# Early partial row sums for the first GNN layer: reloading stored count tiles during the main tile loop

A Trainium2 kernel in raw Bass, reviewed for correctness before it was run.

## The reference

~~~python
import numpy as np
import jax
import jax.numpy as jnp
def _softmax(x, axis=-1):
    return jax.nn.softmax(x, axis=axis)
def _gelu(x):
    return jax.nn.gelu(x, approximate=True)
def _silu(x):
    return jax.nn.silu(x)
def _sigmoid(x):
    return jax.nn.sigmoid(x)
def _layernorm(x, axis=-1, eps=1e-05):
    m = jnp.mean(x, axis=axis, keepdims=True)
    v = jnp.var(x, axis=axis, keepdims=True)
    return (x - m) / jnp.sqrt(v + eps)
def _scatter_add(tgt, idx, src, axis=0):
    return tgt.at[idx].add(src)
def _segment_sum(src, seg, n):
    return jax.ops.segment_sum(src, seg, n)
kernel_name = 'mk_gnn_resnorm_d2_gnn_r8_638852'
def setup_inputs(seed: int=0):
    np.random.seed(seed)
    _w = jnp.asarray
    def _rec_inputs():
        import jax
        import jax.numpy as jnp
        _gk = jax.random.key(seed)
        x = -0.000202 + 1 * jax.random.normal(jax.random.fold_in(_gk, 1), (6250, 128), jnp.float32)
        src = jax.random.randint(jax.random.fold_in(_gk, 2), (200000,), 0, 6250, jnp.int32)
        dst = jax.random.randint(jax.random.fold_in(_gk, 3), (200000,), 0, 6250, jnp.int32)
        _o = jnp.argsort(dst, stable=True)
        src = src[_o]
        dst = dst[_o]
        edge_type_200 = jax.random.randint(jax.random.fold_in(_gk, 13), (200000,), 0, 200, jnp.int32)
        return (x, src, dst, edge_type_200)
    x, src, dst, edge_type_200 = _rec_inputs()
    def _L0_gnn_setup():
        import jax, jax.numpy as jnp
        import numpy as np
        N, E, D, R = (6250, 100000, 128, 200)
        key = jax.random.key(seed)
        ks = jax.random.split(key, 8)
        h = jax.random.normal(ks[0], (N, D), jnp.float32)
        emb_rel = jax.random.normal(ks[1], (R, D), jnp.float32)
        loop_weight = jax.random.normal(ks[2], (D, D), jnp.float32) * 0.05
        attn_fc_w = jax.random.normal(ks[3], (D, 3 * D), jnp.float32) * 0.05
        attn_fc2_w = jax.random.normal(ks[4], (1, D), jnp.float32) * 0.05
        src = jax.random.randint(ks[5], (E,), 0, N)
        dst = jax.random.randint(ks[6], (E,), 0, N)
        etype = jax.random.randint(ks[7], (E,), 0, R)
        return {'h': h, 'emb_rel': emb_rel, 'loop_weight': loop_weight, 'attn_fc_w': attn_fc_w, 'attn_fc2_w': attn_fc2_w, 'src': src, 'dst': dst, 'etype': etype}
    _L0_gnn_all = _L0_gnn_setup()
    _L0_gnn_in = {k: v for k, v in _L0_gnn_all.items() if k in ('emb_rel', 'loop_weight', 'attn_fc_w', 'attn_fc2_w')}
    del _L0_gnn_all
    def _L1_gnn_setup():
        import jax, jax.numpy as jnp
        import numpy as np
        N_NODES = 12500
        N_EDGES = 80000
        N_RELS = 200
        D = 128
        RRELU_SLOPE = (1.0 / 8.0 + 1.0 / 3.0) / 2.0
        def rrelu(x):
            return jnp.where(x >= 0, x, x * RRELU_SLOPE)
        def _layer(h, e_h, src, dst, iso_mask, norm, W_r, W_sl, W_el):
            self_msg = jnp.where(iso_mask[:, None], h @ W_el, h @ W_sl)
            msg = (e_h + h[src]) @ W_r
            agg = jax.ops.segment_sum(msg, dst, num_segments=h.shape[0])
            return rrelu(agg * norm + self_msg)
        key = jax.random.key(seed)
        ks = jax.random.split(key, 12)
        inp = {'ent_embed': jax.random.normal(ks[0], (N_NODES, D), dtype=jnp.float32), 'rel_embed': jax.random.normal(ks[1], (N_RELS, D), dtype=jnp.float32), 'norm': jax.random.uniform(ks[2], (N_NODES, 1), dtype=jnp.float32), 'src': jax.random.randint(ks[3], (N_EDGES,), 0, N_NODES), 'dst': jax.random.randint(ks[4], (N_EDGES,), 0, N_NODES), 'rel_id': jax.random.randint(ks[5], (N_EDGES,), 0, N_RELS)}
        scale = 1.0 / np.sqrt(D)
        for i, name in enumerate(['W_r1', 'W_sl1', 'W_el1', 'W_r2', 'W_sl2', 'W_el2']):
            inp[name] = jax.random.uniform(ks[6 + i], (D, D), dtype=jnp.float32, minval=-scale, maxval=scale)
        return inp
    _L1_gnn_all = _L1_gnn_setup()
    _L1_gnn_in = {k: v for k, v in _L1_gnn_all.items() if k in ('rel_embed', 'W_r1', 'W_sl1', 'W_el1', 'W_r2', 'W_sl2', 'W_el2')}
    del _L1_gnn_all
    return {'x': x, 'src': src, 'dst': dst, 'edge_type_200': edge_type_200, 'L0_gnn_emb_rel': _L0_gnn_in['emb_rel'], 'L0_gnn_loop_weight': _L0_gnn_in['loop_weight'], 'L0_gnn_attn_fc_w': _L0_gnn_in['attn_fc_w'], 'L0_gnn_attn_fc2_w': _L0_gnn_in['attn_fc2_w'], 'L1_gnn_rel_embed': _L1_gnn_in['rel_embed'], 'L1_gnn_W_r1': _L1_gnn_in['W_r1'], 'L1_gnn_W_sl1': _L1_gnn_in['W_sl1'], 'L1_gnn_W_el1': _L1_gnn_in['W_el1'], 'L1_gnn_W_r2': _L1_gnn_in['W_r2'], 'L1_gnn_W_sl2': _L1_gnn_in['W_sl2'], 'L1_gnn_W_el2': _L1_gnn_in['W_el2']}
def reference(x, src, dst, edge_type_200, L0_gnn_emb_rel, L0_gnn_loop_weight, L0_gnn_attn_fc_w, L0_gnn_attn_fc2_w, L1_gnn_rel_embed, L1_gnn_W_r1, L1_gnn_W_sl1, L1_gnn_W_el1, L1_gnn_W_r2, L1_gnn_W_sl2, L1_gnn_W_el2):
    import jax
    import jax.numpy as jnp
    def _L0_gnn_ref(h, emb_rel, loop_weight, attn_fc_w, attn_fc2_w, src, dst, etype):
        import jax, jax.numpy as jnp
        import numpy as np
        N, E, D, R = (6250, 100000, 128, 200)
        num_nodes = h.shape[0]
        Ws, Wd, Wr = jnp.split(attn_fc_w, 3, axis=1)
        hs = h[src]
        a = hs @ Ws.T + h[dst] @ Wd.T + emb_rel[etype] @ Wr.T
        e = jax.nn.leaky_relu((a @ attn_fc2_w.T)[:, 0], 0.01)
        m = jax.ops.segment_max(e, dst, num_segments=num_nodes)
        w = jnp.exp(e - m[dst])
        denom = jax.ops.segment_sum(w, dst, num_segments=num_nodes)
        alpha = w / denom[dst]
        agg = jax.ops.segment_sum(alpha[:, None] * hs, dst, num_segments=num_nodes)
        deg = jax.ops.segment_sum(jnp.ones_like(e), dst, num_segments=num_nodes)
        agg = jnp.where(deg[:, None] > 0, agg, h)
        return agg + h @ loop_weight
    def _L1_gnn_ref(ent_embed, rel_embed, norm, src, dst, rel_id, W_r1, W_sl1, W_el1, W_r2, W_sl2, W_el2):
        import jax, jax.numpy as jnp
        import numpy as np
        N_NODES = 12500
        N_EDGES = 80000
        N_RELS = 200
        D = 128
        RRELU_SLOPE = (1.0 / 8.0 + 1.0 / 3.0) / 2.0
        def rrelu(x):
            return jnp.where(x >= 0, x, x * RRELU_SLOPE)
        def _layer(h, e_h, src, dst, iso_mask, norm, W_r, W_sl, W_el):
            self_msg = jnp.where(iso_mask[:, None], h @ W_el, h @ W_sl)
            msg = (e_h + h[src]) @ W_r
            agg = jax.ops.segment_sum(msg, dst, num_segments=h.shape[0])
            return rrelu(agg * norm + self_msg)
        num_nodes = ent_embed.shape[0]
        e_h = rel_embed[rel_id]
        in_deg = jax.ops.segment_sum(jnp.ones_like(dst), dst, num_segments=num_nodes)
        iso_mask = in_deg == 0
        h = ent_embed
        for W_r, W_sl, W_el in [(W_r1, W_sl1, W_el1), (W_r2, W_sl2, W_el2)]:
            h = _layer(h, e_h, src, dst, iso_mask, norm, W_r, W_sl, W_el)
        return h
    deg = jnp.maximum(jax.ops.segment_sum(jnp.ones(dst.shape, jnp.float32), dst, num_segments=6250), 1.0)
    deg_isqrt = deg ** (-0.5)
    x = _layernorm(x + _L0_gnn_ref(x, L0_gnn_emb_rel, L0_gnn_loop_weight, L0_gnn_attn_fc_w, L0_gnn_attn_fc2_w, src, dst, edge_type_200), axis=-1)
    x = _layernorm(x + _L1_gnn_ref(x, L1_gnn_rel_embed, deg_isqrt[:, None], src, dst, edge_type_200, L1_gnn_W_r1, L1_gnn_W_sl1, L1_gnn_W_el1, L1_gnn_W_r2, L1_gnn_W_sl2, L1_gnn_W_el2), axis=-1)
    return x
_drawn_inputs = setup_inputs
def setup_inputs(seed=0):
    import zlib
    import numpy as np
    out = dict(_drawn_inputs(seed))
    spreads = {}
    factors = {}
    for name, (base, spread) in spreads.items():
        noise = np.random.default_rng([zlib.crc32(name.encode()), seed]).standard_normal(out[name].shape)
        drawn = base * np.exp(spread * noise) if base else spread * noise
        out[name] = jnp.asarray(drawn.astype(out[name].dtype))
    for name, factor in factors.items():
        out[name] = (out[name] * factor).astype(out[name].dtype)
    return out
~~~

## The kernel before

This version passed the check below.

Parts that the change does not touch are left out, as marked.

~~~python
from contextlib import ExitStack, contextmanager
import concourse.bass as bass
from concourse import mybir
F32 = mybir.dt.float32
BF16 = mybir.dt.bfloat16
I32 = mybir.dt.int32
I16 = mybir.dt.int16
ALU = mybir.AluOpType
ACT = mybir.ActivationFunctionType
AX = mybir.AxisListType.X
P = 128
N, D, R, E = 6250, 128, 200, 200000
R2 = R - P
TN = 125
NT = N // TN
PAIRS = NT // 2
C = 33
HC = C // 2
WIN = C * P
GRAN = 32
EP = 125
EW = E // EP
NS = EW // GRAN
HW = 132
CUTS = ((0, 112), (112, EP))
G = 5
KG = N // G
TG = TN // G
GC = 2
GW = GC * P // GRAN
GB = 128
NGB = -(-KG // GB)
KGP = NGB * GB
HI = NT
CW = G * HI
GROUPS = (4, 4, 4, 4, 3, 3, 3)
JB = max(GROUPS)
BT = len(GROUPS)
GROUP_AT = [sum(GROUPS[:j_]) for j_ in range(BT)]
BCH = JB * GC
HGR = 32
NHG = KGP // HGR
HNODES = HGR * G
XP = 25
NXP = NT // XP
QB = 4
QK = 4
QW = WIN // (QB * QK)
RING = 12
BIG = 1e30
SHIFT = 128.0
NBK = 2
RD = 4
HS = HI + 2
HH = HS // 2
ND3 = 3 * D
SLOPE = (1.0 / 8.0 + 1.0 / 3.0) / 2.0
EPS = 1e-5
NBMAX = -(-E // WIN)
PADW = -(-(NBMAX * WIN) // P) - E // P + 1
PAD = P * PADW
NODST = 16383.0
GRP = 4
NG = -(-C // GRP)
TGRP = 8
NTG = -(-C // TGRP)
L0_LINKS = 37
PIECES = []
for t_ in range(NT - 1):
    for h_ in range(t_ + 1, HI, HH):
        PIECES.append((0, t_, h_, min(h_ + HH, HI)))
LOWER = len(PIECES)
for t_ in range(NT):
    PIECES += [(1, t_, 0, HH), (1, t_, HH, HS)]
PIECES_TO = []
for m_, (k_, t_, h_, e_) in enumerate(PIECES):
    if e_ == (HI if k_ == 0 else HS):
        PIECES_TO.append(m_ + 1)
assert EP * EW == E and NS * GRAN == EW and NT * TN == N and KG * G == N and TG * G == TN and sum(GROUPS) == TG and JB <= 4
assert QB * QK * QW == WIN and QW % C == 0 and CW <= 256 and NXP * XP == NT and NBMAX * WIN <= E + PAD
SEQ = {}
# ... lines 82 to 91 left out
        SEQ["turned", 1] = len(SEQ)
        for b_ in range(NGB):
            SEQ["idx", b_] = len(SEQ)
    for j_ in range(BT):
        SEQ["cnt", t_, j_] = len(SEQ)
        if 1 <= t_ < NT - 1 and j_ == 2:
            SEQ["types", t_ + 1] = len(SEQ)
        if 1 <= t_ < NT - 1 and j_ == 3:
            SEQ["turned", t_ + 1] = len(SEQ)
class Chain:
    def __init__(self, eng, sem, passed):
        self.passed = passed
        self.eng, self.sem, self.base, self.count = eng, sem, 0, 0
    def link(self, ins):
        ins.then_inc(self.sem, 1)
        self.count += 1
        self.eng.wait_ge(self.sem, self.base + self.count)
    def link_alone(self, ins):
        self.link(ins)
        self.eng.nop().then_inc(self.passed, 1)
    @contextmanager
    def turns(self, turn, each, turns):
# ... lines 114 to 118 left out
def build(nc, x, src, dst, etype, emb_rel, loop_w, fc_w, fc2_w, rel_emb, W_r, W_sl, W_el, out):
    ctx = ExitStack()
    with ctx:
        def sb(name, shape, dt=F32):
            return ctx.enter_context(nc.sbuf_tensor(name, shape, dt))
        def sem(name):
            return ctx.enter_context(nc.semaphore(name))
        def dram(name, shape, dt):
            return nc.dram_tensor(name, shape, dt, kind="Internal").ap()
# ... lines 128 to 136 left out
        AW = 46464
# ... lines 138 to 158 left out
        ROWS_AT = at_[0]
        rows = carve([P, 2, C, HW])
        hot = carve([P, RING, P])
        HOTB_AT = at_[0]
        hotb = carve([P, C, P], BF16)
        toh = carve([P, C, R], BF16)
        LIST_AT = at_[0]
        dB = carve([P, WIN], I16)
        eB = carve([P, WIN], I16)
        tohT0 = carve([P, WIN], BF16)
        drow = carve([P, QK, QW])
        AT_AT = at_[0]
        AT = carve([P, HI, TN], BF16)
        OHM_AT = at_[0]
        ohm = carve([P, 2, BCH, CW], BF16)
        ohl = carve([P, 2, BCH, P], BF16)
        ctb = carve([P, 2, 2, TN], BF16)
        yr = carve([P, 2, D])
        hotT, tohT1 = dB.bitcast(BF16), eB.bitcast(BF16)
        here(0)
        xs = carve([P, NT, HW])
        dall = carve([P, EW], I32)
        wfc = carve([P, ND3])
        embr = carve([P, 2, D])
        relr = carve([P, 2, D])
        relT = carve([P, R])
        assert at_[0] <= 9600
        here(9600)
# ... lines 187 to 192 left out
        IDX_AT = 16000 - 2 * KGP
        SRC_AT = at_[0]
        srcl = carve([P, EW], I32)
        REC_AT = at_[0]
# ... lines 197 to 253 left out
        FS = sb("FS", [P, C])
        LS = sb("LS", [P, C])
# ... lines 256 to 261 left out
        M = sb("M", [P, C])
# ... lines 263 to 267 left out
        XY = sb("XY", [1, 2, P])
# ... lines 269 to 304 left out
        bank01 = [ctx.enter_context(nc.psum_tensor(f"bank{i}", [P, 512], F32)) for i in range(2)]
        pair = [ctx.enter_context(nc.psum_tensor(f"pair{i}", [P, 1024], F32)) for i in range(NBK)]
        bank67 = [ctx.enter_context(nc.psum_tensor(f"bank{i}", [P, 512], F32)) for i in (6, 7)]
# ... lines 308 to 313 left out
        S = {}
        spare = ("u_done th_ready th_ps cf_ready cf_ps z_ready w_ready wm acc_c fin pb ev oh hotT_ready hot_ready ct_done cte at_stored "
                 "dr_stored ld_dr dr_summed ld_wide self_used self_ps xT xTc relT_ps relT_c relW_ps relW_used deg_ps var recc_ready "
                 "recs_ready st_rec gath0 gath1 ld_w0 ld_w1 ld_xt0 ld_xt1 ld_xt2 x1_ready hT hTc nm h0 h1 r1 res_set hs_ready pd "
                 "sum_read half_done ring0 ring1 ring2 ring3 ring4 h_ready var2 rs2 o_ready").split()
        def s(name):
            if name not in S:
                S[name] = s(spare.pop()) if name.startswith("g_") else sem(name)
            return S[name]
        def seq(*key):
            return SEQ[key]
        def slot(n):
            return bank[2 + 2 * (n % NBK)]
        def group_of(n, gi):
            return bank[2 + 2 * (n % NBK) + gi // 2][:, gi % 2 * CW:(gi % 2 + 1) * CW]
        def groups_of(n, w):
            two = pair[n % NBK]
            if w == 4:
                return two[:, :].rearrange("p (b f) -> p b f", b=2)[:, :, 0:2 * CW].rearrange("p b (d h) -> p h b d", h=HI)
            return two[:, 0:2 * CW].rearrange("p (d h) -> p h d", h=HI), two[:, 512:512 + CW].rearrange("p (d h) -> p h d", h=HI)
        def every(t, k):
# ... lines 335 to 370 left out
        ROWS_STORED = 16 * 2 * NXP
        def sp_fast(sp):
            def load_lists(t):
# ... lines 374 to 376 left out
                for a, w in ((src, srcw), (dst, dstw), (etype, etw)):
                    sp.dma_start(w[:, t % 2, :], a[bass.ds(first, WIN)].rearrange("(p c) -> p c", c=C)).then_inc(s("ld_w%d" % (t % 2)), 16)
                sp.dma_start(xt[0:TN, t % 3, :], x[t * TN:(t + 1) * TN]).then_inc(s("ld_xt%d" % (t % 3)), 16)
                return first
            def load_wide(t, first):
                if t >= 1:
                    sp.wait_ge(s("pb"), seq("dr", t - 1, QK - 1) + 1)
                for a, w in ((d16, dB), (e16, eB)):
                    sp.dma_start(w[:], a[bass.ds(first, WIN)].partition_broadcast(P)).then_inc(s("ld_wide"), 16)
            def reshape_terms(t):
                sp.wait_ge(s("ev"), seq("dr", t, QK - 1) + 1)
                for b in range(QB):
                    sp.dma_start(drs[t % 2, :, b * QK * QW:(b + 1) * QK * QW], drow[GRAN * b:GRAN * b + 3].rearrange("p k w -> p (k w)"))\
# ... lines 390 to 393 left out
                sp.dma_start(drw[:], drs[t % 2].rearrange("j (p c) -> p j c", c=C)).then_inc(s("ld_dr"), 16)
            def store_counts(t):
                sp.wait_ge(s("ev"), seq("cnt", t, BT - 1) + 1)
                sp.dma_start(counts[t][:, 0:HI * TN], AT[:, :, :].rearrange("p h d -> p (h d)")).then_inc(s("at_stored"), 16)
                sp.wait_ge(s("ev"), seq("turned", t) + 1)
                sp.dma_start(counts[t][:, HI * TN:HS * TN], ctb[:, t % 2, :, :].rearrange("p h d -> p (h d)")).then_inc(s("at_stored"), 16)
            def store_x1(t):
                sp.wait_ge(s("x1_ready"), t + 1)
                sp.dma_start(x1d[t * TN:(t + 1) * TN], yr[0:TN, t % 2, :]).then_inc(s("x1_stored"), 16)
            def load_piece(m):
                k, t, h0, h1 = PIECES[m]
                sp.wait_ge(s("at_stored"), 32 * (t + 1))
                if m >= RD:
                    sp.wait_ge(s("piece_done"), m - RD + 1)
                sp.dma_start(ring[:, m % RD, 0:h1 - h0, :].rearrange("p h d -> p (h d)"), counts[t][:, h0 * TN:h1 * TN])\
                    .then_inc(s("ring%d" % (m % RD)), 16)
            sp.wait_ge(s("pad_ready"), 1)
            sp.dma_start(rec[E // GRAN:E // GRAN + 6], agg2[0:6, 0, 0:2 * GRAN]).then_inc(s("st_rec"), 16)
            f0 = load_lists(0)
# ... lines 413 to 415 left out
            load_wide(1, f1)
            reshape_terms(0)
            sp.wait_ge(s("recs_ready"), 1)
            for a, b in CUTS:
                sp.dma_start(rec[0:E // GRAN].rearrange("(p j) r -> p j r", p=EP)[a:b], recs[a:b]).then_inc(s("st_rec"), 16)
            for t in range(NT):
                if t + 2 < NT:
                    f2 = load_lists(t + 2)
                    load_wide(t + 2, f2)
                if t + 1 < NT:
                    reshape_terms(t + 1)
                else:
                    for m in range(RD):
                        load_piece(m)
                if t < NT - 1:
                    store_x1(t)
                store_counts(t)
            store_x1(NT - 1)
            for m in range(RD, len(PIECES)):
# ... lines 435 to 452 left out
        def pool_fast(pool):
# ... lines 454 to 485 left out
            for j in range(4):
                pool.wait_ge(s("out%d" % j), 16 * len(range(j, NT, 4)))
        def act_shared(act):
            for d_, s_ in ((w2[:], fc2_w.rearrange("a k -> k a")), (wfc[:], fc_w),
# ... lines 490 to 498 left out
        def act_evac(act, n, o, i):
            act.wait_ge(s("pb"), n + 1)
            act.activation(o, i, ACT.Copy).then_inc(s("ev"), 1)
        def act_fast(act):
            def terms(t):
# ... lines 504 to 511 left out
            def types(t):
                n = seq("turned", t)
                b_ = slot(n)
                act.wait_ge(s("pb"), n + 1)
                if t >= 2:
                    act.wait_ge(s("at_stored"), 32 * (t - 1))
                    act.wait_ge(s("pd0"), t - 1)
                act.activation(ctb[:, t % 2, 0, :], b_[:, 0:TN], ACT.Copy)
                act.activation(ctb[0:R2, t % 2, 1, :], b_[0:R2, P:P + TN], ACT.Copy).then_inc(s("ev"), 1)
            def batch(t, j):
                if j == 0 and t >= 1:
                    act.wait_ge(s("at_stored"), 32 * t)
                    act.wait_ge(s("pd0"), t)
                n = seq("cnt", t, j)
                d0, w = GROUP_AT[j] * G, GROUPS[j]
                if w == 4:
                    act_evac(act, n, AT[:, :, d0:d0 + w * G].rearrange("p h (b d) -> p h b d", b=2), groups_of(n, w))
                else:
                    two, one = groups_of(n, w)
                    act.wait_ge(s("pb"), n + 1)
                    act.activation(AT[:, :, d0:d0 + 2 * G], two, ACT.Copy)
                    act.activation(AT[:, :, d0 + 2 * G:d0 + 3 * G], one, ACT.Copy).then_inc(s("ev"), 1)
            def self_in(t):
                act.wait_ge(s("xT"), t + 1)
                act.activation(nT[:, 0, 0:TN], bank[1][:, 0:TN], ACT.Copy).then_inc(s("xTc"), 1)
            def roots(t):
                act.wait_ge(s("var"), t + 1)
                act.activation(nv[0:TN, 1, :], nv[0:TN, 0, :], ACT.Sqrt).then_inc(s("rs1"), 1)
            def node_t(n):
                act.wait_ge(s("hT"), n + 1)
                if n < NT:
                    act.activation(nT[:, 1, 0:TN], bank[6][:, ND3:ND3 + TN], ACT.Copy).then_inc(s("hTc"), 1)
                else:
                    act.activation(nT[:, n % 2, 0:TN], bank[n % 2][:, 0:TN], ACT.Copy).then_inc(s("hTc"), 1)
            def node_a(k, t):
                n = k * NT + t
                b_ = bank[6] if k == 0 else bank[2 + n % 2]
                act.wait_ge(s("nm"), n + 1)
                act.activation(hs[k][0:TN, t, 0:D], b_[0:TN, 2 * D:ND3], ACT.Copy).then_inc(s("h0"), 1)
                if n >= 2:
                    act.wait_ge(s("res_set"), n - 1)
                act.activation(slt[0:TN, n % 2, :], b_[0:TN, D:2 * D], ACT.Copy, scale=niso[0:TN, t:t + 1]).then_inc(s("h0"), 1)
            def node_b(k, t):
                n = k * NT + t
                act.wait_ge(s("r1"), n + 1)
                act.activation(hs[k][0:TN, t, D:2 * D], tmp[0:TN, n % 2, :], ACT.Copy).then_inc(s("h1"), 1)
            act.wait_ge(s("relT_ps"), 1)
            act.activation(relT[:], bank[2][:, 0:R], ACT.Copy).then_inc(s("relT_c"), 1)
# ... lines 560 to 563 left out
            for t in range(NT):
# ... lines 565 to 570 left out
                        batch(t, j)
                act.wait_ge(s("z_ready"), t + 1)
                act.activation(wexp[:, 0:C], z[:, 0:C], ACT.Exp).then_inc(s("w_ready"), 1)
                act.wait_ge(s("w_ready"), t + 1)
                for c in range(C):
                    n = t * C + c
                    if n >= RING:
                        act.wait_ge(s("acc_c"), n - RING + 1)
                    act.activation(hot[:, n % RING, :], hotb[:, c, :], ACT.Copy, scale=wexp[:, c:c + 1]).then_inc(s("wm"), 1)
                if t + 1 < NT:
                    terms(t + 1)
                if t == 0:
                    roots(0)
                    types_in(1)
                    types(1)
                    for b in range(NGB):
                        n = seq("idx", b)
                        act_evac(act, n, idx[:, b * GB:(b + 1) * GB, :], slot(n)[:, :].rearrange("p (m g) -> p g m", g=GB))
                    for j in range(BT):
                        batch(0, j)
                    node_t(0)
                    node_a(0, 0)
                elif t < NT - 1:
                    for j in range(3):
                        batch(t, j)
                    roots(t)
                    types_in(t + 1)
                    batch(t, 3)
                    types(t + 1)
                    for j in range(4, BT - 1):
                        batch(t, j)
                    node_t(t)
                    batch(t, BT - 1)
                    node_a(0, t)
                else:
                    roots(t)
                    node_t(t)
                    node_a(0, t)
            node_b(0, NT - 1)
            node_t(NT)
            for t in range(NT):
                if t + 1 < NT:
# ... lines 613 to 618 left out
        def pe_shared(pe):
            pe.wait_ge(s("ld_att"), 16 * 5)
            pe.matmul(bank[0][:, 0:ND3], w2[:, 0:1].broadcast_to([P, P]), wfc[:], start=True, stop=True).then_inc(s("vb_ps"), 1)
            pe.matmul(bank[1][:, 0:1], wfc[:, D:2 * D], w2[:, 0:1], start=True, stop=True).then_inc(s("vd_ps"), 1)
            pe.wait_ge(s("hist_ready"), 1)
# ... lines 624 to 631 left out
        def pe_fast(pe):
# ... lines 633 to 639 left out
            def self_out(t):
                pe.wait_ge(s("xTc"), t + 1)
                pe.matmul(bank[1][0:TN, P:P + D + 1], nT[:, 0, 0:TN], wlp[:, 0:D + 1], start=True, stop=True).then_inc(s("self_ps"), 1)
            def before(n):
                if n >= NBK:
                    pe.wait_ge(s("ev"), n - NBK + 1)
                return slot(n)
            def terms(t):
                pe.wait_ge(s("hotT_ready"), t + 1)
                for k in range(QK):
                    n = seq("dr", t, k)
                    b_ = before(n)
                    for b in range(QB):
# ... lines 653 to 656 left out
                        r = pe.matmul(o, Zr[0:R2, 1, 0:3], tohT1[0:R2, cs], start=False, stop=True)
                    r.then_inc(s("pb"), 1)
            def types_in(t):
                n = seq("types", t)
                b_ = before(n)
                pe.wait_ge(s("hot_ready"), t + 1)
                for c in range(C):
                    r = pe.matmul(b_[0:TN, 0:R], hotb[:, c, 0:TN], toh[:, c, :], start=(c == 0), stop=(c == C - 1))
                r.then_inc(s("pb"), 1)
            def types(t):
                n = seq("turned", t)
                b_ = before(n)
                pe.wait_ge(s("ev"), seq("types", t) + 1)
                pe.matmul(b_[:, 0:TN], ctd[0:TN, 0:P], identb[0:TN, 0:TN], start=True, stop=True)
                pe.matmul(b_[0:R2, P:P + TN], ctd[0:TN, P:R], identb[0:TN, 0:TN], start=True, stop=True).then_inc(s("pb"), 1)
            def degree(t):
                pe.wait_ge(s("ev"), seq("turned", t) + 1)
                o = sums[0:TN, D + 2:D + 3]
                pe.matmul(o, ctb[:, t % 2, 0, :], onesb[:, 0:1], start=True, stop=False)
                pe.matmul(o, ctb[0:R2, t % 2, 1, :], onesb[0:R2, 0:1], start=False, stop=True)
            def batch(t, j):
                pe.wait_ge(s("oh"), BT * t + j + 1)
                sl = (BT * t + j) % 2
                n = seq("cnt", t, j)
                before(n)
                for gi in range(GROUPS[j]):
                    for c in range(GC):
                        r = pe.matmul(group_of(n, gi), ohl[:, sl, gi * GC + c, :], ohm[:, sl, gi * GC + c, :],
                                      start=(c == 0), stop=(c == GC - 1))
                r.then_inc(s("pb"), 1)
            def x1_in(t):
                pe.wait_ge(s("x1_ready"), t + 1)
                if t >= 1:
                    pe.wait_ge(s("row_read"), t)
                pe.transpose(bank[6][:, ND3:ND3 + TN], yr[0:TN, t % 2, :], ident[0:TN, 0:TN]).then_inc(s("hT"), 1)
            def x1_node(t):
                pe.wait_ge(s("hTc"), t + 1)
                pe.matmul(bank[6][0:TN, 0:ND3], nT[:, 1, 0:TN], wall[:, 0, :], start=True, stop=True).then_inc(s("nm"), 1)
            def row(t):
                pe.wait_ge(s("ev"), seq("cnt", t, BT - 1) + 1)
                pe.wait_ge(s("h0"), 2 * t + 2)
                pe.wait_ge(s("hs_ready"), t + 1)
                o = bank[6][0:TN, 0:ND3]
                for h in range(t + 1):
# ... lines 701 to 708 left out
            for k in range(2):
                pe.matmul(bank[4 + k][:, 0:D], relT[:, 0:P], wall[:, k, 2 * D:ND3], start=True, stop=True)
                pe.matmul(bank[4 + k][0:R2, D:2 * D], relT[:, P:R], wall[:, k, 2 * D:ND3], start=True, stop=True).then_inc(s("relW_ps"), 1)
            pe.wait_ge(s("relW_used"), 1)
            terms(0)
            types_in(0)
            types(0)
            for t in range(NT):
# ... lines 717 to 744 left out
                if t == 0:
                    types_in(1)
                    types(1)
                    for b in range(NGB):
# ... lines 749 to 751 left out
                        for m in range(2 * GC):
                            r = pe.transpose(b_[:, m * P:(m + 1) * P], recc[:, b % 2, m // GC, (m % GC) * P:(m % GC + 1) * P], ident[:])
                        r.then_inc(s("pb"), 1)
                    for j in range(BT):
                        batch(0, j)
                    x1_in(0)
                    x1_node(0)
                elif t < NT - 1:
                    for j in range(3):
                        batch(t, j)
                    types_in(t + 1)
                    batch(t, 3)
                    types(t + 1)
                    for j in range(4, BT - 1):
                        batch(t, j)
                    x1_in(t)
                    batch(t, BT - 1)
                    x1_node(t)
            pe.wait_ge(s("ev"), len(SEQ))
            pe.wait_ge(s("self_used"), NT)
            def node_t(t):
                n = NT + t
                pe.wait_ge(s("h_ready"), t + 1)
                pe.transpose(bank[n % 2][:, 0:TN], h1r[0:TN, t % 4, :], ident[0:TN, 0:TN]).then_inc(s("hT"), 1)
            def node_m(t):
                n = NT + t
                pe.wait_ge(s("hTc"), n + 1)
                if t >= 2:
                    pe.wait_ge(s("r1"), n - 1)
                    pe.wait_ge(s("h0"), 2 * (n - 1))
                pe.matmul(bank[2 + n % 2][0:TN, 0:ND3], nT[:, n % 2, 0:TN], wall[:, 1, :], start=True, stop=True).then_inc(s("nm"), 1)
            AMID = {2: (node_t, NT - 3), 3: (node_m, NT - 4), 6: (node_t, NT - 2), 7: (node_m, NT - 3),
                    10: (node_t, NT - 1), 11: (node_m, NT - 2), 15: (node_m, NT - 1)}
            for m, (k, t, h0, h1) in enumerate(PIECES):
                job = t if k == 0 else NT - 1 + t
                first = t + 1 if k == 0 else 0
                last = HI if k == 0 else HS
                o = bank[4 + job % 2][0:TN, 0:ND3]
                if h0 == first and job >= 2:
                    pe.wait_ge(s("sum_read"), job - 1)
                pe.wait_ge(s("ring%d" % (m % RD)), 16 * (m // RD + 1))
                for h in range(h0, h1):
                    if k == 0 and t == 0:
                        if h == 26:
                            x1_in(NT - 1)
                        if h == 34:
                            x1_node(NT - 1)
                        if h == NT - 1:
                            pe.wait_ge(s("hs_ready"), NT)
                    if k == 1 and t == 0:
                        if h in AMID:
                            step, tile = AMID[h]
                            step(tile)
                        if h < HI:
                            pe.wait_ge(s("hs_ready"), NT + h + 1)
                    if h < HI:
                        r = pe.matmul(o, ring[0:TN, m % RD, h - h0, :], hs[k][0:TN, h, :], start=(h == first), stop=(h == last - 1))
# ... lines 809 to 819 left out
        def dve_shared(v, link):
# ... lines 821 to 901 left out
            link(v.tensor_reduce(okf[0:1, 0:1], tst[0:1, 2, 0:NT], AX, ALU.add))
            v.nop().then_inc(s("bad_ready"), 1)
            v.wait_ge(s("bad_ps"), 1)
            link(v.tensor_reduce(okf[0:1, 1:2], bank[2][0:1, 128:130], AX, ALU.add))
            link(v.tensor_tensor(okf[0:1, 2:3], okf[0:1, 0:1], okf[0:1, 1:2], ALU.add))
            v.tensor_scalar(ok_i[:], okf[0:1, 2:3], 0.0, None, ALU.is_equal).then_inc(s("ok_ready"), 1)
        def dve_fast(v, link):
            for k in range(2):
                v.wait_ge(s("relW_ps"), k + 1)
                for h, n_ in ((0, P), (1, R2)):
# ... lines 912 to 916 left out
                    link(v.tensor_tensor(parts[2], tmp[0:n_, h, :], parts[1], ALU.subtract))
            v.nop().then_inc(s("relW_used"), 1)
            v.wait_ge(s("consts"), 2)
            v.tensor_copy(identb[:], ident[:])
# ... lines 921 to 955 left out
            def prepare_edges(t):
# ... lines 957 to 961 left out
                if t >= 1:
                    v.wait_ge(s("wm"), C * t)
                    v.wait_ge(s("pb"), seq("types", t - 1) + 1)
                paired(hotb, dl2, C)
                paired(toh, et2, C).then_inc(s("hot_ready"), 1)
# ... lines 967 to 973 left out
            def weights(t):
# ... lines 975 to 979 left out
                link(v.tensor_tensor_scan(lf[:], Kx[:, 0:C], u[:], 0.0, ALU.add, ALU.max))
                v.tensor_tensor_scan(lm_in[:, ::-1], Kx[:, C:0:-1], lf[:, ::-1], 0.0, ALU.add, ALU.max).then_inc(s("th_ready"), 1)
                v.scalar_tensor_tensor(le[:], u[:], 0.01, u[:], ALU.mult, ALU.max)
                if 1 <= t < NT - 1:
# ... lines 984 to 1017 left out
            def node_in(k, t):
                n = k * NT + t
                b_ = bank[6] if k == 0 else bank[2 + n % 2]
                v.wait_ge(s("nm"), n + 1)
                v.wait_ge(s("h0"), 2 * n + 2)
                v.scalar_tensor_tensor(acc[0:TN, t, :], b_[0:TN, 0:D], iso[0:TN, t:t + 1], slt[0:TN, n % 2, :], ALU.mult, ALU.add)\
                    .then_inc(s("res_set"), 1)
                if n >= 2:
                    v.wait_ge(s("hs_ready"), n - 1)
                v.tensor_tensor(tmp[0:TN, n % 2, :], b_[0:TN, 2 * D:ND3], hs[k][0:TN, t, 0:D], ALU.subtract).then_inc(s("r1"), 1)
            def node_out(k, t):
                n = k * NT + t
                v.wait_ge(s("h1"), n + 1)
                v.tensor_tensor(hs[k][0:TN, t, 2 * D:ND3], tmp[0:TN, n % 2, :], hs[k][0:TN, t, D:2 * D], ALU.subtract)\
                    .then_inc(s("hs_ready"), 1)
            def row_sum(t):
                v.wait_ge(s("pd0"), t + 1)
                v.wait_ge(s("res_set"), t + 1)
                a, n_ = acc[0:TN, t, :], norm[0:TN, t:t + 1]
                link(v.scalar_tensor_tensor(a, bank[6][0:TN, 0:D], n_, a, ALU.mult, ALU.add))
                link(v.scalar_tensor_tensor(a, bank[6][0:TN, D:2 * D], n_, a, ALU.mult, ALU.add))
                v.scalar_tensor_tensor(a, bank[6][0:TN, 2 * D:ND3], n_, a, ALU.mult, ALU.add).then_inc(s("row_read"), 1)
            def batch(t, j):
                n = BT * t + j
                if j == 0:
                    for kind in range(2):
                        r = v.tensor_copy(idx2[:, t % 2, kind, :].rearrange("p (g c t) -> p g c t", c=GC, t=2),
                                          idx[:, t * TG:(t + 1) * TG, kind * GC:(kind + 1) * GC][:, :, :, None].broadcast_to([P, TG, GC, 2]))
                    link(r)
                if n >= 2:
                    v.wait_ge(s("pb"), seq("cnt", (n - 2) // BT, (n - 2) % BT) + 1)
                c0, n_ = GROUP_AT[j] * GC * 2, GROUPS[j] * GC
                for kind, o in ((0, ohm), (1, ohl)):
# ... lines 1051 to 1073 left out
            for t in range(NT):
                more = t + 1 < NT
                if not more:
                    node_in(0, t - 1)
                    node_out(0, t - 1)
                    for j in range(2):
                        batch(t, j)
                    row_sum(t - 1)
                    for j in range(2, BT):
                        batch(t, j)
                weights(t)
                if more:
                    prepare_wide(t + 1)
                if t == 0:
                    finalize(0)
                    prepare_edges(1)
                    for b in range(NGB):
                        v.wait_ge(s("ld_rec%d" % b), 16)
                        if b >= 2:
                            v.wait_ge(s("pb"), seq("idx", b - 2) + 1)
                        for m in range(2):
                            w = recw[:, b, :, m * GRAN:(m + 1) * GRAN]
                            o = recc[:, b % 2, m, :].rearrange("p (j r) -> p j r", r=GRAN)
                            r = v.tensor_scalar(o, w, kcol[:, b:b + 1], None, ALU.subtract) if m == 0 else v.tensor_copy(o, w)
                        r.then_inc(s("recc_ready"), 1)
                    v.wait_ge(s("ev"), seq("idx", NGB - 1) + 1)
                    for j in range(BT):
                        batch(0, j)
                    normalise(0)
                elif more:
                    for j in range(2):
                        batch(t, j)
                    prepare_edges(t + 1)
                    batch(t, 2)
                    finalize(t)
                    batch(t, 3)
                    normalise(t)
                    batch(t, 4)
                    row_sum(t - 1)
                    for j in range(5, BT):
                        batch(t, j)
                else:
                    finalize(t)
                    normalise(t)
                if more:
                    terms(t + 1)
            node_in(0, NT - 1)
            node_out(0, NT - 1)
            def layer_sum(job, t, o):
                b_, n_ = bank[4 + job % 2], norm[0:TN, t:t + 1]
                v.wait_ge(s("piece_done"), PIECES_TO[job])
                link(v.scalar_tensor_tensor(o, b_[0:TN, 0:D], n_, acc[0:TN, t, :], ALU.mult, ALU.add))
                link(v.scalar_tensor_tensor(o, b_[0:TN, D:2 * D], n_, o, ALU.mult, ALU.add))
                v.scalar_tensor_tensor(o, b_[0:TN, 2 * D:ND3], n_, o, ALU.mult, ALU.add).then_inc(s("sum_read"), 1)
                v.wait_ge(s("sum_read"), job + 1)
            for t in range(NT + 3):
                if t < NT:
# ... lines 1131 to 1133 left out
                    if t < NT - 1:
                        if t == 2:
                            row_sum(NT - 1)
                        layer_sum(t, t, o)
                        v.scalar_tensor_tensor(o, o, SLOPE, o, ALU.mult, ALU.max).then_inc(s("h_ready"), 1)
                    else:
                        v.wait_ge(s("row_read"), NT)
                        v.scalar_tensor_tensor(o, acc[0:TN, t, :], SLOPE, acc[0:TN, t, :], ALU.mult, ALU.max).then_inc(s("h_ready"), 1)
                        v.wait_ge(s("h_ready"), NT)
                if t >= 3:
# ... lines 1144 to 1150 left out
            for t in range(NT):
# ... lines 1152 to 1162 left out
                link(v.bn_aggr(mv[0:TN, t, :], stat[0:TN, :]))
                v.nop().then_inc(s("var2"), 1)
                if t >= 1:
                    normalised(t - 1)
# ... lines 1167 to 1201 left out
        g_mrun = carve([P, NT])
        def g_tile(t_, i):
            return t_[:, bass.ds(i, 1), :].rearrange("p a f -> p (a f)")
        def sp_general(sp):
# ... lines 1206 to 1257 left out
        def act_general(act):
# ... lines 1259 to 1290 left out
            act.activation(rstd[0:TN], mv[0:TN, :, 1], ACT.Sqrt, bias=epst[0:TN, 0:1]).then_inc(s("rs"), 1)
            act.activation(norm[0:TN], degs[0:TN], ACT.Sqrt).then_inc(s("rs"), 1)
            nodes(1)
            nodes(2)
            act.wait_ge(s("g_var"), 3)
            act.activation(rstd[0:TN], mv[0:TN, :, 1], ACT.Sqrt, bias=epst[0:TN, 0:1]).then_inc(s("rs"), 1)
        def pe_general(pe):
# ... lines 1298 to 1362 left out
            for k in (1, 2):
# ... lines 1364 to 1371 left out
                with pe.Fori(0, NT) as i:
# ... lines 1373 to 1376 left out
                    pe.sem_clear(s("g_fs"))
                    pe.matmul(bank[6][0:TN, 0:D], g_sT[:, 0:TN], wall[:, k - 1, 2 * D:ND3], start=True, stop=True).then_inc(s("g_fo"), 1)
        def dve_general(v):
            gc = [0]
# ... lines 1381 to 1399 left out
            link(v.memset(g_ssd[:], 0.0))
            v.nop().then_inc(s("g_start"), 1)
            v.wait_ge(s("g_pads"), 3)
            link(v.tensor_copy(g_iota[:], g_iota_i[:]))
# ... lines 1404 to 1412 left out
            link(v.tensor_scalar(g_vrb[:], ones[:], g_v3[:, 2:3], None, ALU.mult))
            v.nop().then_inc(s("g_vr"), 1)
            v.wait_ge(s("g_v3"), 3)
            link(v.tensor_copy(g_rrow[:], bank[6][:, 0:R]))
# ... lines 1417 to 1423 left out
            v.wait_ge(s("g_nd"), NT)
            v.tensor_reduce(g_small[:, 0:1], g_ssd[:, :, 0], AX, ALU.min).then_inc(s("g_low"), 1)
            v.tensor_reduce(g_small[0:1, 3:4], g_rrow[0:1, :], AX, ALU.min)
            v.wait_ge(s("g_low_ps"), 1)
# ... lines 1428 to 1436 left out
            turn_over()
            v.nop().then_inc(s("g_freec"), 1)
            with v.Fori(0, NT) as i:
                one = bass.ds(i, 1)
                link(v.memset(g_cacc[:], 0.0))
                turn_over()
                with v.Fori(0, NBMAX) as b:
# ... lines 1444 to 1450 left out
                    link(r)
                    v.nop().then_inc(s("g_mask"), 1)
                    v.wait_ge(s("g_c"), 1)
                    link(v.tensor_tensor(g_cacc[:], g_cacc[:], bank[4][:, 0:R], ALU.add))
                    turn_over("c")
                    v.nop().then_inc(s("g_freec"), 1)
                link(v.tensor_reduce(fin[:, 1:2], g_cacc[:], AX, ALU.add))
                v.tensor_scalar(niso[:, one], fin[:, 1:2], 0.0, None, ALU.is_gt)
                v.tensor_scalar(iso[:, one], fin[:, 1:2], 0.0, None, ALU.is_equal)
                link(v.tensor_scalar(degs[:, one], fin[:, 1:2], 1.0, None, ALU.max))
                v.nop().then_inc(s("g_cc"), 1)
                v.wait_ge(s("g_ed"), 1)
                turn_over("ed")
            v.memset(g_mrun[:], 0.0)
            link(v.memset(g_acc[:], 0.0))
            turn_over()
            v.nop().then_inc(s("g_free0"), 1)
            with v.Fori(0, NBMAX) as b:
                v.wait_ge(s("g_win"), 48)
                v.sem_clear(s("g_win"))
                v.nop().then_inc(s("g_go"), 1)
                link(v.tensor_copy(LS[:], etw[:, 0, :]))
                for c in range(C):
# ... lines 1474 to 1477 left out
                v.wait_ge(s("g_gath0"), (b + 1) * (16 * C))
                v.nop().then_inc(s("dve_passed"), 1)
                link(v.tensor_tensor(u[:], g_rows[:, :, D], g_rv[:], ALU.add))
                v.tensor_scalar(g_up[:, 0:C], u[:], low, 1.0, ALU.subtract, ALU.add).then_inc(s("g_up"), 1)
# ... lines 1482 to 1484 left out
                with v.Fori(0, NT) as i:
# ... lines 1486 to 1491 left out
                    link(r)
                    v.nop().then_inc(s("g_mask"), 1)
                    for g in range(NG):
                        w = min(GRP, C - g * GRP)
                        v.wait_ge(s("g_mt"), (g * GRP + w - 1) // TGRP + 1)
                        v.wait_ge(s("g_u"), g + 1)
                        v.tensor_tensor_reduce(g_hot[:, g * GRP:g * GRP + w, :], g_hotT[:, g * GRP:g * GRP + w, :],
                                               bank[6 + g % 2][:, 0:w * P].rearrange("p (c e) -> p c e", e=P), 1.0, 0.0,
                                               ALU.mult, ALU.max, g_gmax[:, g:g + 1]).then_inc(s("g_mx"), 1)
                    v.wait_ge(s("g_mx"), NG)
                    def max_of(o, top):
# ... lines 1503 to 1513 left out
                    link(v.tensor_copy(g_bm3[:, 2, :], r2))
                    v.nop().then_inc(s("g_bm"), 1)
                    link(v.tensor_tensor(z[:, C:C + 1], mold, bm1, ALU.subtract))
                    v.wait_ge(s("g_lk"), 1)
# ... lines 1518 to 1664 left out
_INS = ['x', 'src', 'dst', 'edge_type_200', 'L0_gnn_emb_rel', 'L0_gnn_loop_weight', 'L0_gnn_attn_fc_w', 'L0_gnn_attn_fc2_w',
        'L1_gnn_rel_embed', 'L1_gnn_W_r1', 'L1_gnn_W_sl1', 'L1_gnn_W_el1', 'L1_gnn_W_r2', 'L1_gnn_W_sl2', 'L1_gnn_W_el2']
def kernel(**inputs):
# ... lines 1668 to 1673 left out
    for name in _INS:
        v = _np.ascontiguousarray(inputs[name])
        arrays[f"in_{name}_dram"] = v
        a[name] = nc.dram_tensor(f"in_{name}_dram", v.shape, _mybir.dt.from_np(v.dtype), kind="ExternalInput").ap()
    out = nc.dram_tensor("out_0_dram", (N, D), F32, kind="ExternalOutput").ap()
# ... lines 1679 to 1685 left out
~~~

## The change

The layer-0 aggregation of the blocks h > t of each row t was left entirely to the tail of the kernel, after the main loop over 50 node tiles. This version moves part of that work into the loop. At two places per tile ("mid" and "end") the tensor engine multiplies up to 12 or 20 stored count blocks of an earlier row `r` with node features that are already finished, and the vector engine adds the result into `acc[r]`. The "mid" blocks get their own buffer; the "end" blocks borrow the part of `hs0` that is not yet filled. `DONE_TO` records how far each row has come, so the tail pieces start there.

~~~diff
--- before.py
+++ after.py
@@ -64,11 +64,22 @@
 NG = -(-C // GRP)
 TGRP = 8
 NTG = -(-C // TGRP)
 L0_LINKS = 37
+SLEN = {"end": 20, "mid": 12}
+STRETCH, DONE_TO = {"end": {}, "mid": {}}, [t_ + 1 for t_ in range(NT)]
+for t_ in range(12, NT - 1):
+    for kind_ in ("end", "mid"):
+        room = min(SLEN[kind_], (HI - 1 - t_) * ND3 // TN - 3) if kind_ == "end" else SLEN[kind_]
+        r_ = max(range(2, 34), key=lambda r: (min(room, t_ - DONE_TO[r]), -r))
+        n_ = min(room, t_ - DONE_TO[r_])
+        if n_ >= 5:
+            STRETCH[kind_][t_] = (r_, DONE_TO[r_], DONE_TO[r_] + n_)
+            DONE_TO[r_] += n_
+STRETCHES = {kind_: sorted(STRETCH[kind_]) for kind_ in STRETCH}
 PIECES = []
 for t_ in range(NT - 1):
-    for h_ in range(t_ + 1, HI, HH):
+    for h_ in range(DONE_TO[t_], HI, HH):
         PIECES.append((0, t_, h_, min(h_ + HH, HI)))
 LOWER = len(PIECES)
 for t_ in range(NT):
     PIECES += [(1, t_, 0, HH), (1, t_, HH, HS)]
@@ -97,8 +108,12 @@
         if 1 <= t_ < NT - 1 and j_ == 2:
             SEQ["types", t_ + 1] = len(SEQ)
         if 1 <= t_ < NT - 1 and j_ == 3:
             SEQ["turned", t_ + 1] = len(SEQ)
+        if j_ == 4 and t_ in STRETCH["mid"]:
+            SEQ["mid", t_] = len(SEQ)
+    if t_ in STRETCH["end"]:
+        SEQ["end", t_] = len(SEQ)
 class Chain:
     def __init__(self, eng, sem, passed):
         self.passed = passed
         self.eng, self.sem, self.base, self.count = eng, sem, 0, 0
@@ -173,8 +188,9 @@
         ohm = carve([P, 2, BCH, CW], BF16)
         ohl = carve([P, 2, BCH, P], BF16)
         ctb = carve([P, 2, 2, TN], BF16)
         yr = carve([P, 2, D])
+        held_mid = carve([P, SLEN["mid"], TN], BF16)
         hotT, tohT1 = dB.bitcast(BF16), eB.bitcast(BF16)
         here(0)
         xs = carve([P, NT, HW])
         dall = carve([P, EW], I32)
@@ -321,8 +337,13 @@
                 S[name] = s(spare.pop()) if name.startswith("g_") else sem(name)
             return S[name]
         def seq(*key):
             return SEQ[key]
+        def held(kind, n):
+            if kind == "mid":
+                return held_mid[:, 0:n, :]
+            flat = hs0.rearrange("p t f -> p (t f)")
+            return flat[:, NT * ND3 - n * TN:NT * ND3].rearrange("p (h d) -> p h d", d=TN)
         def slot(n):
             return bank[2 + 2 * (n % NBK)]
         def group_of(n, gi):
             return bank[2 + 2 * (n % NBK) + gi // 2][:, gi % 2 * CW:(gi % 2 + 1) * CW]
@@ -399,8 +420,15 @@
                 sp.dma_start(counts[t][:, HI * TN:HS * TN], ctb[:, t % 2, :, :].rearrange("p h d -> p (h d)")).then_inc(s("at_stored"), 16)
             def store_x1(t):
                 sp.wait_ge(s("x1_ready"), t + 1)
                 sp.dma_start(x1d[t * TN:(t + 1) * TN], yr[0:TN, t % 2, :]).then_inc(s("x1_stored"), 16)
+            def load_stretch(kind, t):
+                r, h0, h1 = STRETCH[kind][t]
+                e = STRETCHES[kind].index(t)
+                if e >= 1:
+                    sp.wait_ge(s("pb"), seq(kind, STRETCHES[kind][e - 1]) + 1)
+                sp.wait_ge(s("at_stored"), 32 * (r + 1))
+                sp.dma_start(held(kind, h1 - h0).rearrange("p h d -> p (h d)"), counts[r][:, h0 * TN:h1 * TN]).then_inc(s("ld_" + kind), 16)
             def load_piece(m):
                 k, t, h0, h1 = PIECES[m]
                 sp.wait_ge(s("at_stored"), 32 * (t + 1))
                 if m >= RD:
@@ -421,8 +449,11 @@
             for t in range(NT):
                 if t + 2 < NT:
                     f2 = load_lists(t + 2)
                     load_wide(t + 2, f2)
+                for kind in ("mid", "end"):
+                    if t in STRETCH[kind]:
+                        load_stretch(kind, t)
                 if t + 1 < NT:
                     reshape_terms(t + 1)
                 else:
                     for m in range(RD):
@@ -530,8 +561,11 @@
                     two, one = groups_of(n, w)
                     act.wait_ge(s("pb"), n + 1)
                     act.activation(AT[:, :, d0:d0 + 2 * G], two, ACT.Copy)
                     act.activation(AT[:, :, d0 + 2 * G:d0 + 3 * G], one, ACT.Copy).then_inc(s("ev"), 1)
+            def pass_on(kind, t):
+                act.wait_ge(s("read_" + kind), STRETCHES[kind].index(t) + 1)
+                act.nop().then_inc(s("ev"), 1)
             def self_in(t):
                 act.wait_ge(s("xT"), t + 1)
                 act.activation(nT[:, 0, 0:TN], bank[1][:, 0:TN], ACT.Copy).then_inc(s("xTc"), 1)
             def roots(t):
@@ -576,8 +610,10 @@
                     n = t * C + c
                     if n >= RING:
                         act.wait_ge(s("acc_c"), n - RING + 1)
                     act.activation(hot[:, n % RING, :], hotb[:, c, :], ACT.Copy, scale=wexp[:, c:c + 1]).then_inc(s("wm"), 1)
+                if t - 1 in STRETCH["end"]:
+                    pass_on("end", t - 1)
                 if t + 1 < NT:
                     terms(t + 1)
                 if t == 0:
                     roots(0)
@@ -596,12 +632,14 @@
                     roots(t)
                     types_in(t + 1)
                     batch(t, 3)
                     types(t + 1)
-                    for j in range(4, BT - 1):
-                        batch(t, j)
+                    batch(t, 4)
+                    if t in STRETCH["mid"]:
+                        pass_on("mid", t)
+                    batch(t, 5)
                     node_t(t)
-                    batch(t, BT - 1)
+                    batch(t, 6)
                     node_a(0, t)
                 else:
                     roots(t)
                     node_t(t)
@@ -683,8 +721,18 @@
                     for c in range(GC):
                         r = pe.matmul(group_of(n, gi), ohl[:, sl, gi * GC + c, :], ohm[:, sl, gi * GC + c, :],
                                       start=(c == 0), stop=(c == GC - 1))
                 r.then_inc(s("pb"), 1)
+            def stretch(kind, t):
+                r_, h0, h1 = STRETCH[kind][t]
+                n = seq(kind, t)
+                b_ = before(n)
+                at = held(kind, h1 - h0)
+                pe.wait_ge(s("ld_" + kind), 16 * (STRETCHES[kind].index(t) + 1))
+                pe.wait_ge(s("hs_ready"), t)
+                for h in range(h0, h1):
+                    r = pe.matmul(b_[0:TN, 0:ND3], at[0:TN, h - h0, :], hs0[0:TN, h, :], start=(h == h0), stop=(h == h1 - 1))
+                r.then_inc(s("pb"), 1)
             def x1_in(t):
                 pe.wait_ge(s("x1_ready"), t + 1)
                 if t >= 1:
                     pe.wait_ge(s("row_read"), t)
@@ -761,13 +809,17 @@
                         batch(t, j)
                     types_in(t + 1)
                     batch(t, 3)
                     types(t + 1)
-                    for j in range(4, BT - 1):
-                        batch(t, j)
+                    batch(t, 4)
+                    if t in STRETCH["mid"]:
+                        stretch("mid", t)
+                    batch(t, 5)
                     x1_in(t)
-                    batch(t, BT - 1)
+                    batch(t, 6)
                     x1_node(t)
+                    if t in STRETCH["end"]:
+                        stretch("end", t)
             pe.wait_ge(s("ev"), len(SEQ))
             pe.wait_ge(s("self_used"), NT)
             def node_t(t):
                 n = NT + t
@@ -783,9 +835,9 @@
             AMID = {2: (node_t, NT - 3), 3: (node_m, NT - 4), 6: (node_t, NT - 2), 7: (node_m, NT - 3),
                     10: (node_t, NT - 1), 11: (node_m, NT - 2), 15: (node_m, NT - 1)}
             for m, (k, t, h0, h1) in enumerate(PIECES):
                 job = t if k == 0 else NT - 1 + t
-                first = t + 1 if k == 0 else 0
+                first = DONE_TO[t] if k == 0 else 0
                 last = HI if k == 0 else HS
                 o = bank[4 + job % 2][0:TN, 0:ND3]
                 if h0 == first and job >= 2:
                     pe.wait_ge(s("sum_read"), job - 1)
@@ -1036,8 +1088,16 @@
                 a, n_ = acc[0:TN, t, :], norm[0:TN, t:t + 1]
                 link(v.scalar_tensor_tensor(a, bank[6][0:TN, 0:D], n_, a, ALU.mult, ALU.add))
                 link(v.scalar_tensor_tensor(a, bank[6][0:TN, D:2 * D], n_, a, ALU.mult, ALU.add))
                 v.scalar_tensor_tensor(a, bank[6][0:TN, 2 * D:ND3], n_, a, ALU.mult, ALU.add).then_inc(s("row_read"), 1)
+            def stretch_sum(kind, t):
+                r_ = STRETCH[kind][t][0]
+                b_ = slot(seq(kind, t))
+                v.wait_ge(s("pb"), seq(kind, t) + 1)
+                a, n_ = acc[0:TN, r_, :], norm[0:TN, r_:r_ + 1]
+                link(v.scalar_tensor_tensor(a, b_[0:TN, 0:D], n_, a, ALU.mult, ALU.add))
+                link(v.scalar_tensor_tensor(a, b_[0:TN, D:2 * D], n_, a, ALU.mult, ALU.add))
+                v.scalar_tensor_tensor(a, b_[0:TN, 2 * D:ND3], n_, a, ALU.mult, ALU.add).then_inc(s("read_" + kind), 1)
             def batch(t, j):
                 n = BT * t + j
                 if j == 0:
                     for kind in range(2):
@@ -1081,8 +1141,10 @@
                     row_sum(t - 1)
                     for j in range(2, BT):
                         batch(t, j)
                 weights(t)
+                if t - 1 in STRETCH["end"]:
+                    stretch_sum("end", t - 1)
                 if more:
                     prepare_wide(t + 1)
                 if t == 0:
                     finalize(0)
@@ -1109,10 +1171,12 @@
                     batch(t, 3)
                     normalise(t)
                     batch(t, 4)
                     row_sum(t - 1)
-                    for j in range(5, BT):
-                        batch(t, j)
+                    batch(t, 5)
+                    if t in STRETCH["mid"]:
+                        stretch_sum("mid", t)
+                    batch(t, 6)
                 else:
                     finalize(t)
                     normalise(t)
                 if more:
~~~

## The check

The check is the build for the chip, then a run in the instruction-level simulator with its race detector on. The run must end, and the outputs must be finite and agree with the reference within bounds. The ways it can end:

A. it passes
B. a data race: two accesses to the same memory (SBUF, PSUM or DRAM) that nothing orders, a PSUM bank conflict among them
C. a semaphore race: a wait that different increments can meet, or an increment or clear that is not ordered with a wait and can change what the wait sees
D. deadlock or hang: instructions wait on each other for ever, whether the build finds the cycle, the simulator stops, or the run times out
E. NaN or inf turns up in an output or on the way
F. wrong values: finite, but they differ from the reference by more than the check allows
G. a read of memory that was never written or still holds another tile's data, or an access out of bounds
H. the build refuses the kernel: no space, an operand or instruction that the hardware rules do not allow, or a check of the builder such as low-precision accumulation
I. the chip stops the program with an error

## The review, before the run

**Coverage.** `row(r)` sums h = 0..r, and `DONE_TO[r]` starts at r+1. Stretches extend `DONE_TO[r]`, and pieces begin there with `first = DONE_TO[t]`. At t=12 the plan gives end (2, 3..12) and mid (3, 4..12). No stretch goes past h = 47, so every row keeps at least one piece and `PIECES_TO` stays complete. Rows 0 and 1 are outside `range(2, 34)`, so the special steps at `t == 0` keep their pieces.

**Feature readiness.** `pe.wait_ge(s("hs_ready"), t)` covers tiles 0..t-1, and `h1 <= t`. Safe.

**"end" buffer inside hs0.** The start is NT·ND3 − n·TN.
- With n ≤ (49−t)·384//125 − 3, the start is at least (t+1)·384 + 375, so tiles up to t are untouched.
- Tile t+1 is written only after `nm` from `x1_node(t+1)`, a PE instruction after `stretch("end", t)`.
- Room is 18, 15, 12, 9, 6, 3, 0 for t = 42..48, so the last end stretch is at t ≤ 46. Its `pass_on` falls at t ≤ 47, clear of tile 49, where ACT takes its count batches first.
- What lay in that space before (setup tables such as `relT`) is read before the first tile. SP has since waited on many later `pb` and `ev` values.

**"mid" buffer.** It needs 12·125/2 = 750 words. If `rows` starts at word 16000, the carve ends at 46457 of `AW = 46464`. That is tight but fits.

**Loads.** `load_stretch` waits for the previous reader through `pb`, so one DMA per semaphore is in flight, and PE waits `16 * (index + 1)`. `at_stored >= 32 * (r + 1)` is unambiguous, because ACT's `batch(t, 0)` waits for all earlier stores before a new AT tile can be produced.

**Slots.** SEQ order is cnt4, mid, cnt5, cnt6, end, then the next `dr`. PE, ACT and the numbering agree. `before(n)` protects the pair, and 384 columns fit one bank. Three DVE reads end in `read_*`; two are linked and the third carries the increment. ACT then raises `ev`, so `pe.wait_ge(s("ev"), len(SEQ))` still counts exactly.

**Deadlock.**
- Mid: PE needs `turned(t+1)` evacuated and the load. DVE needs only PE's mid, after `batch(t, 5)`, which waits for cnt3. ACT waits for DVE before its batch 5. PE's cnt6 waits for that pass. No cycle.
- End: PE needs cnt5 evacuated. DVE sums after `weights(t+1)`. ACT passes after its `wm` loop and before `terms`. The second `dr` waits for the pass. The third `dr` already depended on ACT finishing that same loop, so PE must do the accumulation first.
- SP issues each load before `reshape_terms(t+1)` and `store_counts(t)` of the same trip. No cycle.

**acc[r].** `row_sum(r)` is at least four tiles earlier. Linked DVE operations lie between any two sums into one row. Of `idx`, `acc` rows up to 33 can overlap only long-consumed entries.

**Numerics.** The same bf16 products go through fp32 PSUM and are scaled by the same `norm`. Only the order of addition changes.

**Least trusted place.** `act.nop().then_inc(s("ev"), 1)` for mid follows the cnt4 evacuation, which also increments `ev`, with no wait on that activation. The Trainium skill (PSUM page) says a nop's increment can fire while an earlier engine instruction is in flight. In that case PE's wait for cnt4 could be met by the nop. In practice the nop also waits for 5 to 12 matmuls and three DVE operations, and both increments come from one engine in program order. The end pass is safer: ACT has already waited on its own later `w_ready`.

Lesser risks are the semaphore budget (four new names) and hidden overlays past `yr`.

A 69%, B 7%, C 10%, D 4%, E 1%, F 3%, G 1%, H 4%, I 1%.

Forecast: A

## The result

The version failed with a semaphore race.

~~~text
SemaphoreRace: Activation (I-9824) increments semaphore 124:ev from 183 to 184 and is not ordered after PE (I-18402)'s wait for it >= 183, which can be met by Activation (I-9822) (incremented it to 183) and also by this update: on hardware the wait may pass after either.
~~~

## The repair

A later version passed the same check. Against the failing version:

~~~diff
--- before.py
+++ after.py
@@ -557,18 +557,19 @@
                 d0, w = GROUP_AT[j] * G, GROUPS[j]
                 if w == 4:
                     act_evac(act, n, AT[:, :, d0:d0 + w * G].rearrange("p h (b d) -> p h b d", b=2), groups_of(n, w))
                 else:
                     two, one = groups_of(n, w)
                     act.wait_ge(s("pb"), n + 1)
                     act.activation(AT[:, :, d0:d0 + 2 * G], two, ACT.Copy)
                     act.activation(AT[:, :, d0 + 2 * G:d0 + 3 * G], one, ACT.Copy).then_inc(s("ev"), 1)
             def pass_on(kind, t):
+                act.wait_ge(s("ev"), seq(kind, t))
                 act.wait_ge(s("read_" + kind), STRETCHES[kind].index(t) + 1)
                 act.nop().then_inc(s("ev"), 1)
             def self_in(t):
                 act.wait_ge(s("xT"), t + 1)
                 act.activation(nT[:, 0, 0:TN], bank[1][:, 0:TN], ACT.Copy).then_inc(s("xTc"), 1)
             def roots(t):
                 act.wait_ge(s("var"), t + 1)
                 act.activation(nv[0:TN, 1, :], nv[0:TN, 0, :], ACT.Sqrt).then_inc(s("rs1"), 1)
             def node_t(n):
~~~

## Why

**The fault.** `pass_on` lets a nop report that a slot is free, on the same semaphore that activations count up:

`act.wait_ge(s("read_" + kind), STRETCHES[kind].index(t) + 1)`
`act.nop().then_inc(s("ev"), 1)`

At the "mid" place the preceding Activation increment of `ev` is the last activation of `batch(t, 4)`. Nothing makes the nop wait until that activation has completed.

**The numbers.** Lines 82 to 91 are left out, so this count takes the SEQ order from the visible PE and Activation code.
- Before the loop: four "dr", one "types", one "turned", so 6 entries.
- Trip 0: 4 + 1 + 1 + 10 "idx" (`NGB` is 10) + 7 "cnt", so 23.
- Trips 1 to 11: 4 + 7 + 1 + 1 = 13 each, so 143. The total is 172.
- Trip 12: "dr" 172 to 175, cnt0 to cnt2 176 to 178, types 179, cnt3 180, turned 181, cnt4 182, mid 183, cnt5 184.

Trip 12 is the first with a stretch, and its mid stretch is row 3, blocks 4 to 11 (8 blocks). The cnt4 activation therefore takes `ev` to 183 and the mid nop takes it to 184. Those are the message's I-9822 and I-9824. PE's cnt5 calls `before(184)`, which waits for `ev` >= 184 − 2 + 1 = 183. That fits I-18402.

**Why the nop is unordered.**
- The nop waits for `read_mid`, which comes from `stretch_sum`. That waits for the mid matmuls' `pb`.
- PE starts mid after `before(183)`, which asks only for `ev` >= 182, the evacuation of "turned".
- DVE's `batch(t, 5)` before it waits for cnt3's `pb`.
- No link of this chain waits for the cnt4 activation.

So the order in which the nop adds 1 while cnt4 is still being read is allowed. `ev` would then reach 183 by the nop. PE would write cnt5 into slot 184 % 2 = 0, banks 2 and 3, which cnt4 (182 % 2 = 0) also uses.

**The repair.** It is one line in `pass_on`: `act.wait_ge(s("ev"), seq(kind, t))`. For this mid it waits for `ev` >= 183, which is every entry before it. The nop can then only make 183 into 184, and only the cnt4 activation can meet PE's wait for 183.

This is a cure: it adds the missing order between the evacuation and the nop. It cannot deadlock, because it waits only for increments of earlier Activation instructions. The diff holds no other change.

**Not settled.** The run stopped at the first report. It does not show whether the "end" use would have been reported too. There Activation has already waited for its own later `w_ready`. The repair covers both uses, and the repaired version passed.

## On a chip

It could do harm: the Trainium skill (PSUM page) says that a nop runs on the sequencer and that its increment can fire while an earlier engine instruction is still in flight, so PE could write cnt5 into banks that Activation is still reading, and the same page says such a collision raises an error and spoils the reads. The nop also waits for at least five mid matmuls and three Vector operations, so the window may seldom open; no run above was on a chip, so how often is not known.

## The review in hindsight

The review named the cause and chose another letter. Its least trusted place was `act.nop().then_inc(s("ev"), 1)`, with the mechanism right: "PE's wait for cnt4 could be met by the nop". It gave C 10%.

The step that went wrong is the dismissal: "In practice the nop also waits for 5 to 12 matmuls and three DVE operations, and both increments come from one engine in program order." The first half offers elapsed time as if it were an ordering. The second half offers program order as an ordering, against the review's own preceding citation that a nop's increment can fire while an earlier engine instruction is in flight.

Following the chain back from `read_mid` would have closed the question. It ends at `before(183)`, that is `ev` >= 182, one short of the cnt4 evacuation. The following `before(184)` waits for exactly 183, the value that either increment could supply.

The kernel's own habit was a second clue. `link_alone` first calls `self.link(ins)`, which waits for the instruction's own increment, and only then issues its nop; the Vector code writes `link(r)` before `v.nop()` in the same way. `pass_on` had no such wait.

The line "`pe.wait_ge(s("ev"), len(SEQ))` still counts exactly" was true but proved only the total, not which instruction supplied each value.

## What to carry to other kernels

When a nop joins engine instructions in counting up one semaphore, check that it first waits for the completion of the engine increment before it; program order on the engine does not give that. Trace what the nop waits for back to its roots and see whether the preceding evacuation is among them. Correct totals are not enough: for each waited value, ask which increments could supply it. A long chain of other work before the nop may make the bad order rare, but it does not order the two unless something in it waits for that evacuation.
